# A change to a kernel

A Trainium2 kernel in raw Bass. Each change is traced through the code before it is run; then its result is given, and at the end why.

## The inputs

From the reference program:

~~~python
kernel_name = 'mk_xattn_seq_d4_seqx_r4_62b66b'
~~~

The reference program's inputs, by name, type and shape:

~~~text
x: float32 [4, 512, 256]
ctx_768: float32 [4, 64, 192]
L0_xattn_pre_w1: float32 [192, 256]
L0_xattn_pre_w2: float32 [256, 256]
L0_xattn_norm_w: float32 [4, 256]
L0_xattn_in_proj_w: float32 [4, 1024, 256]
L0_xattn_conv_w: float32 [4, 512, 4]
L0_xattn_conv_b: float32 [4, 512]
L0_xattn_x_proj_w: float32 [4, 48, 512]
L0_xattn_dt_proj_w: float32 [4, 512, 16]
L0_xattn_dt_proj_b: float32 [4, 512]
L0_xattn_A_log: float32 [4, 512, 16]
L0_xattn_D_param: float32 [4, 512]
L0_xattn_out_proj_w: float32 [4, 256, 512]
L0_xattn_final_norm_w: float32 [256]
L1_xattn_ln1_w: float32 [256]
L1_xattn_ln1_b: float32 [256]
L1_xattn_ln2_w: float32 [256]
L1_xattn_ln2_b: float32 [256]
L1_xattn_ln3_w: float32 [256]
L1_xattn_ln3_b: float32 [256]
L1_xattn_sa_qw: float32 [256, 256]
L1_xattn_sa_qb: float32 [256]
L1_xattn_sa_kw: float32 [256, 256]
L1_xattn_sa_kb: float32 [256]
L1_xattn_sa_vw: float32 [256, 256]
L1_xattn_sa_vb: float32 [256]
L1_xattn_sa_pw: float32 [256, 256]
L1_xattn_sa_pb: float32 [256]
L1_xattn_ca_qw: float32 [256, 256]
L1_xattn_ca_qb: float32 [256]
L1_xattn_ca_kw: float32 [256, 192]
L1_xattn_ca_kb: float32 [256]
L1_xattn_ca_vw: float32 [256, 192]
L1_xattn_ca_vb: float32 [256]
L1_xattn_ca_pw: float32 [256, 256]
L1_xattn_ca_pb: float32 [256]
L1_xattn_fc1_w: float32 [1024, 256]
L1_xattn_fc1_b: float32 [1024]
L1_xattn_fc2_w: float32 [256, 1024]
L1_xattn_fc2_b: float32 [256]
L2_xattn_wq1: float32 [256, 1024]
L2_xattn_wk1: float32 [256, 1024]
L2_xattn_wv1: float32 [256, 1024]
L2_xattn_wo1: float32 [1024, 256]
L2_xattn_g1: float32 [256]
L2_xattn_b1: float32 [256]
L2_xattn_wq2: float32 [256, 1024]
L2_xattn_wk2: float32 [192, 1024]
L2_xattn_wv2: float32 [192, 1024]
L2_xattn_wo2: float32 [1024, 256]
L2_xattn_g2: float32 [256]
L2_xattn_b2: float32 [256]
L2_xattn_w_ff: float32 [256, 2048]
L2_xattn_b_ff: float32 [2048]
L2_xattn_w_out: float32 [1024, 256]
L2_xattn_b_out: float32 [256]
L2_xattn_g3: float32 [256]
L2_xattn_b3: float32 [256]
L3_xattn_ln1_g: float32 [256]
L3_xattn_ln1_b: float32 [256]
L3_xattn_ln2_g: float32 [256]
L3_xattn_ln2_b: float32 [256]
L3_xattn_ln3_g: float32 [256]
L3_xattn_ln3_b: float32 [256]
L3_xattn_sa_wq: float32 [256, 1024]
L3_xattn_sa_wk: float32 [256, 1024]
L3_xattn_sa_wv: float32 [256, 1024]
L3_xattn_sa_wo: float32 [1024, 256]
L3_xattn_sa_bo: float32 [256]
L3_xattn_ca_wq: float32 [256, 1024]
L3_xattn_ca_wk: float32 [192, 1024]
L3_xattn_ca_wv: float32 [192, 1024]
L3_xattn_ca_wo: float32 [1024, 256]
L3_xattn_ca_bo: float32 [256]
L3_xattn_ff_w1: float32 [256, 2048]
L3_xattn_ff_b1: float32 [2048]
L3_xattn_ff_w2: float32 [1024, 256]
L3_xattn_ff_b2: float32 [256]
~~~

## The kernel

This version passes the check below. Parts that the changes do not touch are left out, as marked.

~~~python
import numpy as np
import concourse.bass as bass
from concourse import mybir
from contextlib import ExitStack
F32 = mybir.dt.float32
ALU = mybir.AluOpType
ACT = mybir.ActivationFunctionType
AX = mybir.AxisListType
P = 128
D = 256
KD = D // P
NB = 4
CTX = 192
EPS = 1e-5
START = 1
NPRE = 64
S0 = 512
T = NPRE + S0
# ... lines 19 to 23 left out
DS = 16
# ... lines 25 to 44 left out
NJ = 2 * DS
NDA = 4
NUH = 5
SLOT = [j % 5 for j in range(20)] + [j % 4 for j in range(NJ - 20)]
BEFORE = [max(i for i in range(-NJ, j) if SLOT[i % NJ] == SLOT[j]) for j in range(NJ)]
YSEG = [(0, 512), (512, 1024), (1024, HC)]
DSEG = [(0, 0, 512), (0, 512, T), (1, T, 1024), (1, 1024, HC)]
YC = 1536
# ... lines 53 to 60 stand in the diff
         ("cv", 3, 2), ("xz", 4, 0), ("xp", 0, 1), ("dt", 0, 2), ("dt", 1, 0), ("xz", 5, 1), ("xz", 6, 0), ("dt", 2, 1),
         ("dt", 3, 0), ("xz", 7, 1)]
# ... lines 63 to 74 stand in the diff
N_LAST = len(LAST_AT)
def before(n, prep, end):
    return prep * min(n + 1, NU) + end * max(n - 1, 0) + (N_LAST if n == NU else 0)
def mamba_stack(nc, hT, IDENT, ONES, ARENA, prefetch, ident, wa, wb, x_t, ctx_t, pre_w, ones, fin_norm):
    ctx = ExitStack()
    with ctx:
        def sb(name, shape, d=F32):
            return ctx.enter_context(nc.sbuf_tensor(name, shape, d))
# ... lines 83 to 89 left out
        WB = sb("WB", [P, B_COLS])
        FIN = sb("FIN", [P, KD])
        EPSC = sb("EPSC", [P, 1])
        HN = sb("HN", [P, KD, T])
        RSTD = sb("RSTD", [P, T])
        XPAD = ARENA[:, A_COLS:A_COLS + KI * (PAD + T)].rearrange("p (c t) -> p c t", c=KI)
        XS = sb("XS", [P, 2 * KI * T])
        ZS = sb("ZS", [P, 2 * KI * T])
        DT = sb("DT", [P, 2 * KI * T])
        DTX = sb("DTX", [P, 2 * KI * T])
        NEGA = sb("NEGA", [P, 2 * KI * DS])
        ALOG = ARENA[:, A_COLS + KI * (PAD + T):A_COLS + KI * (PAD + T + DS)]
        BCF = ARENA[0:NXP, A_COLS + KI * (PAD + T + DS):A_COLS + KI * (PAD + T + DS) + T]
        DG = sb("DG", [P, KI, DC, P])
        DD = sb("DD", [P, 2, KI, P])
        DV = sb("DV", [P, NL, KI])
        BC = sb("BC", [P, NBB, 2, T])
        bc_rows = nc.dram_tensor("bc_rows", (2, NBC * T), F32, kind="Internal").ap()
        DA = sb("DA", [P, NDA, HC])
        UH = sb("UH", [P, NUH, HC])
        Y = ctx.enter_context(nc.psum_tensor("Y", [P, YC], F32))
        U = ctx.enter_context(nc.psum_tensor("U", [P, YC], F32))
        PAIR = ctx.enter_context(nc.psum_tensor("PAIR", [P, 2, 512], F32))
        PAIRS = [PAIR[:, :, :]] + [ps[:, 0:1024].rearrange("p (a n) -> p a n", a=2) for ps in (Y, U)]
# ... lines 114 to 122 left out
        s_full = step("s_full")
        s_free = step("s_free")
# ... lines 125 to 128 left out
        s_z = step("s_z")
# ... lines 130 to 145 left out
        s_hc = step("s_hc")
# ... lines 147 to 167 left out
        with nc.Block() as block:
            @block.sync
            def _(sp):
                sp.dma_start(ZS[:, 0:2 * 2 * D], pre_w).then_inc(s_prew, 16)
                sp.dma_start(XS[:, 0:2 * NB * NPRE], ctx_t).then_inc(s_prew, 16)
# ... lines 173 to 193 left out
                def load_state(n, j):
                    s = j % DS
                    if j >= NBB or not isinstance(n, int) or n:
                        sp.wait_ge(s_hc, START + n * NJ + j - NBB + 1)
# ... lines 198 to 205 left out
                def body(n, scan, prep, end):
# ... lines 207 to 213 left out
                    if not prep:
# ... lines 215 to 218 left out
                    for j in range(NBB, NJ):
                        load_state(n, j)
                        if j == 14 and end and n % NB == 0:
                            load_b(n)
                    if prep:
# ... lines 224 to 230 left out
            def _(pe):
# ... lines 232 to 256 left out
                    mm.then_inc(s_full, 1)
                w_in = WA[:, A_IN:A_XP].rearrange("p (k m) -> p k m", k=KD)
                w_xp = WA[:, A_XP:A_DTO].rearrange("p (k m) -> p k m", k=KI)
# ... lines 260 to 266 stand in the diff
                    done = [0]
                    def use(kind, i):
                        assert uses[done[0]] == (kind, i)
                        if scan or end:
                            pe.wait_ge(s_free, START + base + done[0])
                        elif first_free(done[0]):
                            pe.wait_ge(s_free, START + first_free(done[0]))
                        elif FIRST[done[0]][2] == 1:
                            pe.wait_ge(s_pact, START + KD)
                        elif FIRST[done[0]][2] == 2:
                            pe.wait_ge(s_pact, START + 2 * KD)
                        done[0] += 1
                    def halves(out_rows, lhs, rhs, start, stop):
                        to = PAIRS[0 if scan or end else FIRST[done[0] - 1][2]]
                        for a in range(2):
                            mm = pe.matmul(to[0:out_rows, a, 0:HT], lhs, rhs(a), start=start, stop=stop)
# ... lines 283 to 285 left out
                    def prep_step(kind, i):
                        use(kind, i)
                        if kind == "ms":
# ... lines 289 to 291 left out
                        if kind == "xz":
# ... lines 293 to 314 left out
                            mm = halves(P, w_dto[:, i * P:(i + 1) * P], cut(BCF[NBC:NXP, :]), True, True)
                        mm.then_inc(s_full, 1)
                    def add_up(j, of):
# ... lines 318 to 323 stand in the diff
                                           start=(s == 0), stop=(s == DS - 1), skip_group_check=True)
                        mm.then_inc(s_y, 1)
                        if s == 0:
                            x = of % 2 * (KI * T) + h * HC
                            for c, a, b in DSEG:
                                pe.matmul(Y[:, a:b], DD[:, of // NB % 2, h * HK + c, :], XS[:, x + a:x + b],
# ... lines 330 to 342 left out
                    if not scan and prep:
                        for kind, i, _ in FIRST:
                            prep_step(kind, i)
                        return
# ... lines 347 to 353 stand in the diff
                                use("fn", i)
                                final_mean(i)
                            else:
                                prep_step(kind, i)
                        if scan and j >= 2:
                            add_up(j - 2, n)
                windows(body)
                pe.wait_ge(s_free, START + ALL)
                final_mean(NB - 1)
            @block.scalar
            def _(act):
# ... lines 365 to 367 left out
                def final_rstd(b, use):
# ... lines 369 to 371 left out
                    act.activation(RSTD[:, 0:S0].rearrange("p (a n) -> p a n", a=2), PAIR[:, :, 0:256], ACT.Ln,
                                   bias=EPSC[:, 0:1]).then_inc(s_free, 1)
                    act.wait_ge(s_free, use)
                    act.activation(RSTD[:, 0:S0], RSTD[:, 0:S0], ACT.Exp, scale=-0.5).then_inc(s_rstd, 1)
                def diagonals(nxt, h):
                    if h == 0:
                        act.wait_ge(s_wa, 16 * (nxt // NB) + 16)
                    for c in range(h * HK, h * HK + HK):
                        for j in range(DC):
                            w = A_CONV + c * DC + j
                            act.activation(DG[:, c, j, :], IDENT[:, :], ACT.Copy, scale=WA[:, w:w + 1])
                        ins = act.activation(DD[:, nxt // NB % 2, c, :], IDENT[:, :], ACT.Copy,
                                             scale=DV[:, nxt // NB, c:c + 1])
                    if h:
                        ins.then_inc(s_dg, 1)
# ... lines 387 to 392 left out
                act.wait_ge(s_pmm, START + 2 * KD)
                for m in range(KD):
                    act.activation(hv[:, m, :, 0:NPRE],
# ... lines 396 to 402 stand in the diff
                    off = npar * (KI * T)
                    hb = (nxt % NB) * T
                    k0 = 6
                    step = [0]
                    def own(ins, wait=True):
                        step[0] += 1
                        ins.then_inc(s_ac, 1)
# ... lines 410 to 412 left out
                    def full(kind, i):
                        at[0] = uses.index((kind, i))
                        act.wait_ge(s_full, START + base + at[0] + 1)
                    def pair():
                        return PAIRS[0 if scan or end else FIRST[at[0]][2]][:, :, 0:HT]
                    def squares():
                        if end:
                            act.wait_ge(s_tail, START + n - 1)
                        if not scan:
# ... lines 422 to 424 left out
                    def prep_read(kind, i):
                        full(kind, i)
                        if kind == "ms":
                            own(act.activation(half(RSTD[:, :]), pair(), ACT.Ln, bias=EPSC[:, 0:1]))
                            act.sem_inc(s_free, 1)
                            act.activation(RSTD[:, :], RSTD[:, :], ACT.Exp, scale=-0.5).then_inc(s_rstd, 1)
                        if kind == "xz" and i < KI:
                            act.activation(half(XPAD[:, i, PAD:PAD + T]), pair(), ACT.Copy).then_inc(s_xi, 1)
                            act.wait_ge(s_xi, START + nxt * KI + i + 1)
                            act.sem_inc(s_free, 1)
                        if kind == "xz" and i >= KI:
                            act.activation(half(ZS[:, bass.ds(off + (i - KI) * T, T)]), pair(), ACT.Copy).then_inc(s_z, 1)
                            act.wait_ge(s_z, START + nxt * KI + i - KI + 1)
                            act.sem_inc(s_free, 1)
                        if kind == "cv":
# ... lines 440 to 442 left out
                            act.sem_inc(s_free, 1)
                        if kind == "xp":
                            if scan:
                                act.wait_ge(s_rows, 16 * nxt)
                            act.activation(half(BCF[:, :]), pair()[0:NXP], ACT.Copy).then_inc(s_bcf, 1)
                            act.wait_ge(s_bcf, START + nxt + 1)
                            act.sem_inc(s_free, 1)
                        if kind == "dt":
                            bias = WA[:, A_DTB + i:A_DTB + i + 1]
                            own(act.activation(half(DT[:, bass.ds(off + i * T, T)]), pair(), ACT.Identity, bias=bias))
                            act.sem_inc(s_free, 1)
# ... lines 454 to 466 left out
                    def stream(m):
                        full("O", m)
                        act.activation(half(hT[:, m, bass.ds(((n - 1) % NB) * T, T)]), pair(), ACT.Copy).then_inc(s_add, 1)
                        act.wait_ge(s_add, START + (n - 1) * KD + m + 1)
                        act.sem_inc(s_free, 1)
                        if m == KD - 1:
                            act.sem_inc(s_tail, 1)
                    def silu_x(part=slice(0, KI)):
# ... lines 475 to 477 left out
                        ins = act.activation(x, x, ACT.Silu)
                        if part.stop == KI:
                            ins.then_inc(s_xs, 1)
                            act.preload_act_table_set("natural_log_exp_and_others" if scan else "softplus")
# ... lines 482 to 486 left out
                    def decay(j, n=n):
# ... lines 488 to 491 left out
                        if j >= NDA or end:
                            act.wait_ge(s_scan, START + n * NJ + j - NDA + 1)
                        for c in range(HK):
                            cc = h * HK + c
                            ins = act.activation(DA[:, j % NDA, c * T + 1:(c + 1) * T],
                                                 DT[:, bass.ds(par * (KI * T) + cc * T + 1, T - 1)], ACT.Exp,
                                                 scale=NEGA[:, bass.ds(par * (KI * DS) + cc * DS + s, 1)])
                        ins.then_inc(s_da, 1)
                    if scan and n:
# ... lines 501 to 504 left out
                    if not scan and prep:
# ... lines 506 to 509 left out
                        for kind, i, _ in FIRST[:HEAD]:
                            prep_read(kind, i)
                            if kind == "ms":
                                diagonals(0, 1)
                                rates()
                            if kind == "cv" and i % KD == KD - 1:
                                silu_x(slice(i + 1 - KD, i + 1))
                        act.wait_ge(s_sp, START + 1)
                        act.wait_ge(s_nega, START + 1)
                        for j in range(NDA):
                            decay(j, 0)
                        for kind, i, _ in FIRST[HEAD:]:
                            prep_read(kind, i)
# ... lines 523 to 533 stand in the diff
                        if scan and j + 2 < NJ and (n or j + 2 >= NDA):
# ... lines 535 to 541 stand in the diff
                                final_rstd(i, START + base + uses.index((kind, i)) + 1)
                            else:
                                prep_read(kind, i)
                    assert not prep or step[0] == k0, step
# ... lines 546 to 550 left out
            def _(pool):
# ... lines 552 to 554 left out
                def body(n, scan, prep, end):
                    if not scan:
                        return
                    for j in range(NJ):
                        pool.wait_ge(s_scan, START + n * NJ + j + 1)
                        if prep or j + 1 < NJ:
                            pool.wait_ge(s_u, START + n * NJ + j + 2)
# ... lines 562 to 566 left out
            def _(dve):
                def final_scale(b):
                    dve.wait_ge(s_rstd, START + NU + b + 1)
                    for k in range(KD):
                        x = hT[:, k, b * T + NPRE:(b + 1) * T]
                        ins = dve.scalar_tensor_tensor(out=x, in0=x, scalar=FIN[:, k:k + 1], in1=RSTD[:, 0:S0],
                                                       op0=ALU.mult, op1=ALU.mult)
                    ins.then_inc(s_fin, 1)
                def body(n, scan, prep, end):
                    par = n % 2
                    nxt = n + 1
                    npar = nxt % 2
# ... lines 579 to 585 stand in the diff
                        for k in range(KD):
                            ins = dve.scalar_tensor_tensor(out=HN[:, k, :], in0=hT[:, k, bass.ds(hb, T)],
                                                           scalar=WA[:, A_NORM + k:A_NORM + k + 1],
                                                           in1=RSTD[:, :], op0=ALU.mult, op1=ALU.mult)
                        ins.then_inc(s_hn, 1)
                    def times_x(of, k):
                        dve.wait_ge(s_sp, START + of * (KI // KD) + k // KD + 1)
                        o = of % 2 * (KI * T) + k * T
                        dve.tensor_tensor(DTX[:, bass.ds(o, KD * T)], DT[:, bass.ds(o, KD * T)], XS[:, bass.ds(o, KD * T)],
                                          ALU.mult).then_inc(s_dt2 if k else s_dt, 1)
                    def drive(j):
                        dve.wait_ge(s_bc[j % NBB], 16 * (n * (NJ // NBB) + j // NBB + 1))
                        if n == 0 and j == 0:
                            dve.wait_ge(s_free, START + max(k + 1 for k in range(N_PREP) if FIRST[k][2] == 2))
                        if j == DS:
                            dve.wait_ge(s_dt2, START + n + 1)
                        if j or end:
                            dve.wait_ge(s_scan, START + n * NJ + j)
# ... lines 604 to 607 left out
                    def recur(j):
                        dve.wait_ge(s_u, START + n * NJ + j + 1)
                        dve.wait_ge(s_da, START + n * NJ + j + 1)
                        if BEFORE[j] >= 0 or end:
                            dve.wait_ge(s_y, START + n * NJ + BEFORE[j] + 1)
                        dve.tensor_tensor_scan(UH[:, SLOT[j], :], DA[:, j % NDA, :], U[:, 0:HC], 0.0,
                                               ALU.mult, ALU.add).then_inc(s_scan, 1)
                    def gate(of, h, at):
                        dve.wait_ge(s_y, START + of * NJ + DS * (h + 1))
                        dve.wait_ge(s_zs, START + of + 1)
                        z = ZS[:, bass.ds(at + h * HC, HC)]
                        dve.tensor_tensor(z, Y[:, 0:HC], z, ALU.mult).then_inc(s_yv, 1)
                    if not scan and prep:
# ... lines 621 to 623 left out
                    if scan:
                        dve.wait_ge(s_dt, START + n + 1)
                    for j in range(NJ):
                        if scan:
                            drive(j)
                            recur(j)
                        if n == 0 and j == 5:
                            times_x(0, KD)
                        if end and j == 2:
# ... lines 633 to 639 stand in the diff
                        if prep and j in DTX_AT:
                            times_x(nxt, DTX_AT[j])
                windows(body)
                final_scale(NB - 1)
CTX_C = CTX
NT = 3
NH = 16
SC = 64
HD = 64
FF = 1024
KF = FF // P
QT = S0 // P
HP = NH // 2
NP = HP
NITS = NB * NP
NN = NITS * QT
HPT = (8, 2, 2)
GATED = (False, True, True)
HW = tuple(P // h for h in HPT)
RG = (32, 64, 64)
NTL = tuple(NH // h for h in HPT)
PPT = tuple(h // 2 for h in HPT)
VW = tuple(min(512, NH * w) for w in HW)
VPB = tuple(QT * NH * w // v for w, v in zip(HW, VW))
VIT = tuple(NP // v for v in VPB)
VBASE = tuple(sum(NB * v for v in VPB[:l]) for l in range(NT + 1))
NAT = 12
ALLT = tuple(NB * t for t in NTL)
TBASE = tuple(sum(ALLT[:l]) for l in range(NT + 1))
V_LNG = 0
V_LNB = V_LNG + 3 * KD
V_BQ = V_LNB + 3 * KD
V_BK = V_BQ + 2 * NP
V_BV = V_BK + 2 * NP
V_BO = V_BV + 2 * NP
# ... lines 675 to 678 left out
O_COLS = NTL[1] * D
# ... lines 680 to 683 left out
    at = {1: job(0, 0, 2), 4: job(0, 0, 3)} if l == 0 else {3: job(l, 0, NB - 1)}
# ... lines 685 to 687 left out
    at = {2: job(l, 1, NB - 1)}
# ... lines 689 to 703 left out
def pj_uses(l):
    uses = [("v", r) for r in range(QT)] + [("q", 0), ("k", 0)]
    for it in range(NITS):
# ... lines 707 to 711 left out
        for q, kind in ((0, "mean"), (1, "var")):
            if it - q in LN_AT[l]:
                uses.append((kind, LN_AT[l][it - q]))
        if more_values(l, it):
            uses.append(("v", it // VIT[l] + QT))
    return uses + [("o", (NB - 1) * KD + m) for m in range(KD)]
PJ = {}
for _l in range(NT):
    for _u in pj_uses(_l):
        PJ[(_l,) + _u] = len(PJ)
PJS = {u: sum(v[1] in ("q", "k", "v", "o") for v in list(PJ)[:i]) for u, i in PJ.items()}
def load_vec(sp, VEC, vecs, s_vec, l):
    if HPT[l] == 2:
# ... lines 725 to 728 left out
    for h in range(HPT[l]):
        of = vecs[l, h % 2 * HD:h % 2 * HD + HW[l], V_BQ + h // 2:V_BO]
        sp.dma_start(VEC[h * HW[l]:(h + 1) * HW[l], l % 2, V_BQ:V_BO - h // 2], of).then_inc(s_vec, 16)
def load_pairs(sp, W, whp, s_w, l, c):
    i = (2 * l + c) * NP
    if HPT[l] == 2:
# ... lines 735 to 737 left out
    of = whp[i:i + NP, :, :].rearrange("n p (k x m) -> p n k x m", k=KD, x=3)
    for x in range(2):
        for t in range(NTL[l]):
            for k in range(KD):
                to = W[:, t * PPT[l], k, x, :].rearrange("p (n j d) -> p n j d", j=2, d=HW[l])
                for j in range(2):
                    heads = of[:, t * PPT[l]:(t + 1) * PPT[l], k, x, j * HD:j * HD + HW[l]]
                    sp.dma_start(to[:, :, j, :], heads).then_inc(s_w, 16)
    for k in range(KD):
        sp.dma_start(W[:, :, k, 2, :], of[:, :, k, 2, :]).then_inc(s_w, 16)
def w_loads(l, c):
    return 16 * (18 * min(2 * l + c + 1, 2) + max(2 * l + c - 1, 0))
def transformer_layers(nc, hT, IDENT, ONES, ARENA, VEC, s_w, s_vec, vecs, whp, wo_d, wff_d, ctx_t, out):
    ctx = ExitStack()
    with ctx:
        def sb(name, shape, d=F32):
            return ctx.enter_context(nc.sbuf_tensor(name, shape, d))
# ... lines 755 to 757 left out
        def step(name):
            steps.append(sem(name))
            return steps[-1]
# ... lines 761 to 767 stand in the diff
        ATT = sb("ATT", [P, NAT, S0])
        KB = sb("KB", [P, NP, NB, P])
        VB = sb("VB", [P, NB, NP, P])
        VP = sb("VP", [P, 8192])
        VT = VP[:, 0:4096].rearrange("p (g r c) -> p g r c", g=2, r=QT)
        PT = VP[:, 4096:8192].rearrange("p (h t j q) -> p h t j q", h=2, t=QT, j=2)
        WFF = VP[:, 0:F_COLS]
        PA = sb("PA", [P, 3072])
# ... lines 776 to 779 left out
        QK = sb("QK", [P, 3072])
        Q = QK[:, 0:1024].rearrange("p (n k) -> p n k", n=2)
        K = QK[:, 1024:3072].rearrange("p (n a k) -> p n a k", n=2, a=2)
        GE = QK[:, 0:1024].rearrange("p (n k) -> p n k", n=2)
        GG = QK[:, 1024:2048].rearrange("p (n k) -> p n k", n=2)
        NMX = sb("NMX", [P, 4, 2])
        SUM = sb("SUM", [P, 4, 2])
        INV = sb("INV", [P, 4, 2])
        CST = sb("CST", [P, 2, 3, 8])
        LSQ = sb("LSQ", [P, 2, KD, S0])
        LRS = sb("LRS", [P, 2, S0])
        PS = ctx.enter_context(nc.psum_tensor("PS", [P, 8, 512], F32))
        B_S, B_T, B_V, B_J = 0, 4, 6, 7
        xv = hT[:, :, :].rearrange("p k (b t) -> p k b t", t=T)[:, :, :, NPRE:T]
        def w_tile(l, x, t, k):
            if HPT[l] == 2:
                return W[:, t, k, x, :]
            return W[:, t * PPT[l], k, x, :]
        def w_rows(l, g, k):
            if HPT[l] == 2:
                return W[:, g * QT:(g + 1) * QT, k, 2, :]
            return W[:, :, k, 2, :].rearrange("p n (j d) -> p n j d", j=2)[:, :, :, 0:HW[l]]
        def as_rows(l, ap):
            ap = ap[:, 0:VW[l]]
            if HPT[l] == 2:
                return ap.rearrange("p (n d) -> p n d", d=P)
            return ap.rearrange("p (n j d) -> p n j d", j=2, d=HW[l])
        def wo_of(l, c):
            return WO[:, c, 0:NTL[l] * D].rearrange("p (h m) -> p h m", h=NTL[l])
# ... lines 809 to 812 left out
        s_ctxd = sem("t_context")
# ... lines 814 to 868 left out
        def stream_at(g):
            l, w, b = g // (3 * NB), g // NB % 3, g % NB
            if w == 0:
                return START + max(l * XADD - (NB - 1 - b) * KD, 0) if l else START
# ... lines 873 to 879 stand in the diff
        with nc.Block() as block:
            @block.sync
            def _(sp):
                for s in steps:
                    sp.sem_inc(s, START)
        with nc.Block() as block:
            @block.sync
            def _(sp):
                def load_w(l, c):
                    if c:
                        sp.wait_ge(s_pj, START + PJS[l, "k", ALLT[l] - 1] + 1)
                        sp.wait_ge(s_pj, START + PJS[l, "v", NB * VPB[l] - 1] + 1)
# ... lines 892 to 895 left out
                def load_wo(l, c):
# ... lines 897 to 900 left out
                    if HPT[l] == 2:
                        sp.dma_start(WO[:, c, :], wo_d[2 * l + c, :, :]).then_inc(s_wo[c], 64)
                        return
                    for h in range(HPT[l]):
                        of = wo_d[2 * l + c, h % 2 * HD:h % 2 * HD + HW[l], :].rearrange("p (t q m) -> p t q m", q=PPT[l], m=D)
# ... lines 906 to 914 stand in the diff
                        load_vec(sp, VEC, vecs, s_vec, 2)
                    load_wo(l, 0)
                    load_wo(l, 1)
# ... lines 918 to 925 left out
                    if l + 1 < NT:
                        load_w(l + 1, 0)
                sp.wait_ge(s_x, START + NT * XADD)
# ... lines 929 to 932 left out
            def _(pool):
                pool.memset(EPSC[:, :], EPS).then_inc(s_zero, 1)
                def zero_blocks():
                    pool.memset(KB[:, :, :, :], 0.0).then_inc(s_kbz, 1)
                    pool.memset(VB[:, :, :, :], 0.0).then_inc(s_kbz, 1)
# ... lines 938 to 944 left out
                def scale_probs(l, it):
# ... lines 946 to 948 left out
                    pool.tensor_tensor(p, p, r.unsqueeze(2).broadcast_to([P, 8, SC]), ALU.mult).then_inc(s_cp, 1)
                pool.memset(VP[:, 0:4096], 0.0).then_inc(s_vz, 1)
                zero_blocks()
                for l in range(NT):
# ... lines 953 to 973 left out
            def _(pe):
# ... lines 975 to 980 left out
                def self_attention(l):
# ... lines 982 to 1020 left out
                    def values(it, half):
# ... lines 1022 to 1024 left out
                        pe.wait_ge(s_vn, START + VBASE[l] + vg * QT + QT)
                        pe.wait_ge(s_at, START + TBASE[l] + tt)
                        for kt in range(QT):
                            for j in range(2):
# ... lines 1029 to 1031 left out
                                mm = pe.matmul(PS[r:r + RG[l], B_V, half * 256:(half + 1) * 256],
                                               VT[:, vg % 2, kt, c:c + RG[l]], PT[:, hh % 2, kt, j, :],
                                               start=(kt == 0 and not (shared and (half or h % 2))),
                                               stop=(kt == QT - 1 and not (shared and h % 2 == 0)), skip_group_check=True)
                        mm.then_inc(s_pv, 1)
                    def finish(b, m):
                        take("o", b * KD + m)
                        pe.wait_ge(s_at, START + TBASE[l] + (b + 1) * NTL[l])
                        pe.wait_ge(s_wo[0], 128 + 64 * l)
                        for t in range(NTL[l]):
                            mm = pe.matmul(PS[:, B_J, :], wo[:, t, m * P:(m + 1) * P], ATT[:, (b * NTL[l] + t) % NAT, :],
                                           start=(t == 0), stop=(t == NTL[l] - 1))
# ... lines 1044 to 1047 left out
                    for r in range(QT):
# ... lines 1049 to 1053 left out
                    for it in range(NITS):
                        tt, last = it // PPT[l], it % PPT[l] == PPT[l] - 1
                        for i in (0, 2):
                            n = it * QT + i
# ... lines 1058 to 1074 left out
                                values(it, 0)
                            if i == 0 and last and tt + 1 < ALLT[l]:
                                project("k", tt + 1)
# ... lines 1078 to 1084 stand in the diff
                        finish(NB - 1, m)
# ... lines 1086 to 1092 stand in the diff
                        if i >= 4:
                            pe.wait_ge(s_cse, START + sg - 3)
# ... lines 1095 to 1105 stand in the diff
                    wo = wo_of(l, 1)
                    def query(tt):
                        b, t = tt // NTL[l], tt % NTL[l]
                        pe.wait_ge(s_hn, START + (3 * l + 1) * NB + b + 1)
                        pe.wait_ge(s_cqr, START + TBASE[l] + tt)
                        for k in range(KD):
                            mm = pe.matmul(PS[:, 0, :], w_tile(l, 0, t, k), HN[:, k, b * S0:(b + 1) * S0],
                                           start=(k == 0), stop=(k == KD - 1))
                        mm.then_inc(s_cq, 1)
                    def scores(it):
                        e, tt = l * NITS + it, it // PPT[l]
                        pe.wait_ge(s_cqr, START + TBASE[l] + tt + 1)
                        pe.wait_ge(s_cx, START + (e - 1 if it >= 2 else l * NITS))
                        for qt in range(QT):
# ... lines 1120 to 1122 left out
                    def turn(it):
# ... lines 1124 to 1126 left out
                        for qt in range(QT):
                            mm = pe.transpose(PS[:, 4 + it % 2, qt * P:(qt + 1) * P], PB[:, it % 2, qt * P:(qt + 1) * P], IDENT[:, :])
                        mm.then_inc(s_ct, 1)
                    def values(it):
                        e, tt = l * NITS + it, it // PPT[l]
                        pe.wait_ge(s_ctr, START + e + 1)
                        if it % PPT[l] == 0:
                            pe.wait_ge(s_ca, START + TBASE[l] + (tt - 1 if tt >= 2 else 0))
                        pe.matmul(PS[:, 6 + tt % 2, :], VB[:, it // NP, it % NP, :], PTC[:, it % 2, :],
                                  start=(it % PPT[l] == 0), stop=(it % PPT[l] == PPT[l] - 1)).then_inc(s_co, 1)
                    def finish(b, m):
# ... lines 1138 to 1143 left out
                        pe.wait_ge(s_ca, START + TBASE[l] + (b + 1) * NTL[l])
                        pe.wait_ge(s_wo[1], 128 + 64 * l)
                        for t in range(NTL[l]):
                            mm = pe.matmul(PS[:, bank, :], wo[:, t, m * P:(m + 1) * P], ATT[:, (b * NTL[l] + t) % NAT, :],
                                           start=(t == 0), stop=(t == NTL[l] - 1))
# ... lines 1149 to 1214 left out
            def _(act):
# ... lines 1216 to 1225 left out
                def self_attention(l):
                    def key(tt):
                        t = tt % NTL[l]
                        act.wait_ge(s_pj, START + PJS[l, "k", tt] + 1)
                        act.wait_ge(s_sc, START + l * NN + max(tt - 1, 0) * PPT[l] * QT)
                        c = V_BK + t * PPT[l]
                        if HPT[l] == 8:
                            act.wait_ge(s_mk, START + 3)
                            for a in range(2):
                                ins = act.activation(K[:, tt % 2, a, :], PS[:, B_J, :], ACT.Identity, bias=BKM[:, a, t:t + 1],
                                                     scale=MASK[:, a:a + 1])
                            ins.then_inc(s_k, 1)
# ... lines 1238 to 1242 left out
                    def value_rows(pc):
                        vg, r = pc // QT, pc % QT
                        act.wait_ge(s_pj, START + PJS[l, "v", pc] + 1)
                        act.wait_ge(s_pv, START + l * 2 * NITS + max(vg - 1, 0) * QT * VIT[l] * 2)
                        to = VT[:, vg % 2, r, :]
                        if HPT[l] == 8:
                            act.wait_ge(s_vz, START + 1)
                            to = to.rearrange("p (n q d) -> p n q d", q=4, d=HW[l])[:, :, 0:4:3, :]
                            act.activation(to, as_rows(l, PS[:, B_J, :]), ACT.Copy).then_inc(s_vn, 1)
                        else:
                            act.activation(to, PS[:, B_J, :], ACT.Copy).then_inc(s_vn, 1)
# ... lines 1254 to 1262 left out
                    for r in range(QT):
# ... lines 1264 to 1267 left out
                    for it in range(NITS):
                        tt, last = it // PPT[l], it % PPT[l] == PPT[l] - 1
                        for i in (0, 2):
                            n = it * QT + i
# ... lines 1272 to 1282 left out
                            if i == 2 and more_values(l, it):
                                value_rows(it // VIT[l] + QT)
                    cross_setup(l)
                def cross_setup(l):
                    act.wait_ge(s_kbz, START + 2 * min(l + 1, 2))
                    for i in range(SETUPS[l]):
                        act.wait_ge(s_cs, START + SBASE[l] + i + 1)
                        src = PS[:, setup_bank(i), :]
                        if i < NTL[l]:
                            for h in range(HPT[l]):
                                of = h * HW[l] // RG[l] * RG[l]
                                r, p, j = slice(of, of + RG[l]), i * PPT[l] + h // 2, h % 2
                                c = V_BK + NP + i * PPT[l]
                                to, of = KB[r, p, :, j * SC:(j + 1) * SC], src[r, 0:NB * SC].rearrange("p (b s) -> p b s", b=NB)
                                if HPT[l] == 8:
                                    ins = act.activation(to, of, ACT.Identity, bias=BKM[r, j, 2 + i:3 + i], scale=MASK[r, j:j + 1])
# ... lines 1299 to 1313 stand in the diff
                        act.wait_ge(s_cx, START + l * NITS + it + 1)
                        act.activation(PB[:, it % 2, :], PB[:, it % 2, :], ACT.Exp).then_inc(s_ce, 1)
                    def turned(it):
# ... lines 1317 to 1319 left out
                        act.activation(PTC[:, it % 2, :], PS[:, 4 + it % 2, :], ACT.Copy).then_inc(s_ctr, 1)
                    def output(it):
                        tt = it // PPT[l]
                        b, t = tt // NTL[l], tt % NTL[l]
                        act.wait_ge(s_co, START + l * NITS + it + 1)
                        if tt >= NAT:
                            act.wait_ge(s_x, START + l * XADD + NB * KD + ((tt - NAT) // NTL[l] + 1) * KD)
                        c = V_BV + NP + t * PPT[l]
                        act.activation(ATT[:, tt % NAT, :], PS[:, 6 + tt % 2, :], ACT.Identity,
                                       bias=VEC[:, l % 2, c:c + 1]).then_inc(s_ca, 1)
                    for at in range(NITS + 5):
                        if 0 <= at - 3 < NITS:
                            turned(at - 3)
                        if 0 <= at - 4 < NITS and (at - 4) % PPT[l] == PPT[l] - 1:
# ... lines 1334 to 1376 left out
            def _(dve):
                dve.wait_ge(s_zero, START + 1)
                def masks():
# ... lines 1380 to 1383 left out
                    of = VEC[:, 0, V_BK:V_BV].rearrange("p (i q) -> p i q", q=PPT[0])[:, :, 0]
                    for a in range(2):
                        dve.tensor_scalar(BKM[:, a, :], of, MASK[:, a:a + 1], None, ALU.mult).then_inc(s_mk, 1)
# ... lines 1387 to 1398 left out
                def norm(g):
# ... lines 1400 to 1408 left out
                    for k in range(KD):
# ... lines 1410 to 1412 left out
                        ins = dve.tensor_scalar(v, v, VEC[:, l % 2, c:c + 1], None, ALU.add)
                    ins.then_inc(s_hn, 1)
                def self_attention(l):
                    def query(tt):
                        c = V_BQ + tt % NTL[l] * PPT[l]
                        dve.wait_ge(s_pj, START + PJS[l, "q", tt] + 1)
                        dve.wait_ge(s_sc, START + l * NN + max(tt - 1, 0) * PPT[l] * QT)
# ... lines 1420 to 1432 left out
                    def copies(n):
                        ng = l * NN + n
                        hh, i = n // 2, n % 2
                        for j in range(2):
# ... lines 1437 to 1439 left out
                            dve.tensor_copy(PT[:, hh % 2, :, j, i * P:(i + 1) * P],
                                            PS[:, B_T + j, :].rearrange("p (t q) -> p t q", t=QT)).then_inc(s_pt, 1)
                    def output(tt):
                        b, t = tt // NTL[l], tt % NTL[l]
                        c = V_BV + t * PPT[l]
                        dve.wait_ge(s_pv, START + l * 2 * NITS + 2 * (tt + 1) * PPT[l])
# ... lines 1446 to 1490 left out
                def cross_attention(l):
                    def query(tt):
                        t = tt % NTL[l]
                        dve.wait_ge(s_cq, START + TBASE[l] + tt + 1)
                        if tt >= 2:
                            dve.wait_ge(s_cc, START + l * NITS + (tt - 1) * PPT[l])
# ... lines 1497 to 1501 left out
                    def shift(it):
# ... lines 1503 to 1508 left out
                        dve.tensor_tensor(split(PB[:, it % 2, :]), split(PS[:, 2 + it % 2, :]),
                                          st.unsqueeze(2).broadcast_to([P, 8, SC]), ALU.subtract).then_inc(s_cx, 1)
# ... lines 1511 to 1577 left out
def build(nc, a, out):
    ctx = ExitStack()
    with ctx:
        hT = ctx.enter_context(nc.sbuf_tensor("stream", [P, KD, NB * T], F32))
        IDENT = ctx.enter_context(nc.sbuf_tensor("ident_sb", [P, P], F32))
        ONES = ctx.enter_context(nc.sbuf_tensor("ONES", [P, P], F32))
        ARENA = ctx.enter_context(nc.sbuf_tensor("ARENA", [P, NP * KD * 3 * P], F32))
        VEC = ctx.enter_context(nc.sbuf_tensor("VEC", [P, 2, V_COLS], F32))
# ... lines 1586 to 1671 left out
~~~

## The check

Each version is built for the chip and then run in the instruction-level simulator with its race detector on. The run must end, and the outputs must be finite and agree with the reference within bounds. A version can fail by a data race, a semaphore race, a deadlock, NaN or inf, wrong values, a read of memory that it has not written, or a refusal by the build. The simulator fills memory that was never written with NaN and refuses most reads of bytes that still belong to an earlier tile.

## Change 1, to the kernel above

~~~diff
--- before.py
+++ after.py
@@ -53,8 +53,11 @@
 PREP_AT = {0: ("ms", 0), 4: ("xz", 0), 5: ("xz", 1), 10: ("xz", 2), 11: ("xz", 3), 12: ("cv", 0), 14: ("cv", 1),
            16: ("xz", 4), 18: ("cv", 2), 20: ("cv", 3), 22: ("xp", 0), 23: ("xz", 5), 24: ("dt", 0), 25: ("dt", 1),
            26: ("dt", 2), 27: ("dt", 3), 28: ("xz", 6), 29: ("xz", 7)}
+SECOND_AT = {**{j: u for j, u in PREP_AT.items() if j > 5}, 6: ("ms", 0), 8: ("xz", 0), 9: ("xz", 1)}
 END_AT = {6: ("O", 0), 8: ("O", 1)}
-SILU_X, SILU_Z = 21, 1
+SILU_X = 21
+def begin(n):
+    return 0 if n else 6
 DTX_AT = {30: 0, 31: KD}
 NBB = 4
 FIRST = [("ms", 0, 0), ("xz", 0, 1), ("xz", 1, 2), ("xz", 2, 0), ("xz", 3, 1), ("cv", 0, 2), ("cv", 1, 0), ("cv", 2, 1),
@@ -63,12 +66,13 @@
 HEAD = FIRST.index(("dt", 1, 0)) + 1
 def first_free(i):
     return max([k + 1 for k in range(i) if FIRST[k][2] == FIRST[i][2]], default=0)
-def window_uses(scan, prep, end):
+def window_uses(n, scan, prep, end):
     if not scan and prep:
         return [u[:2] for u in FIRST]
-    return [u for j in range(NJ) for u in slot_uses(j, scan, prep, end)]
-def slot_uses(j, scan, prep, end):
-    return [at[j] for at, on in ((PREP_AT, prep), (END_AT, end), (LAST_AT, scan and not prep)) if on and j in at]
+    return [u for j in range(NJ) for u in slot_uses(n, j, scan, prep, end)]
+def slot_uses(n, j, scan, prep, end):
+    ahead = PREP_AT if n else SECOND_AT
+    return [at[j] for at, on in ((ahead, prep), (END_AT, end), (LAST_AT, scan and not prep)) if on and j in at]
 LAST_AT = {12: ("fn", 0), 17: ("fn", 1), 22: ("fn", 2)}
 N_PREP = len(PREP_AT)
 N_END = len(END_AT)
@@ -260,7 +264,7 @@
                 w_dto = WA[NBC:NXP, A_DTO:A_NORM]
                 w_out = WB[:, B_OUT:B_D].rearrange("p (k m) -> p k m", k=KI)
                 def body(n, scan, prep, end):
-                    uses, base = window_uses(scan, prep, end), before(n, N_PREP, N_END)
+                    uses, base = window_uses(n, scan, prep, end), before(n, N_PREP, N_END)
                     par = n % 2
                     nxt = n + 1
                     npar = nxt % 2
@@ -318,6 +322,8 @@
                         h, s = j // DS, j % DS
                         if s == 0:
                             pe.wait_ge(s_yv, START + 2 * of + h)
+                        if of == 0 and j == 0:
+                            pe.wait_ge(s_free, START + max(k + 1 for k in range(N_PREP) if FIRST[k][2] == 1))
                         pe.wait_ge(s_hc, START + of * NJ + j + 1)
                         for a, b in YSEG:
                             mm = pe.matmul(Y[:, a:b], IDENT[:, :], UH[:, SLOT[j], a:b],
@@ -347,7 +353,7 @@
                     for j in range(NJ):
                         if end and j < 2:
                             add_up(NJ - 2 + j, n - 1)
-                        for kind, i in slot_uses(j, scan, prep, end):
+                        for kind, i in slot_uses(n, j, scan, prep, end):
                             if kind == "O":
                                 project(i)
                             elif kind == "fn":
@@ -396,7 +402,7 @@
                                    U[:, 512 * m:512 * m + 256].rearrange("p (b t) -> p b t", b=NB),
                                    ACT.Copy).then_inc(s_pact, 1)
                 def body(n, scan, prep, end):
-                    uses, base = window_uses(scan, prep, end), before(n, N_PREP, N_END)
+                    uses, base = window_uses(n, scan, prep, end), before(n, N_PREP, N_END)
                     par = n % 2
                     nxt = n + 1
                     npar = nxt % 2
@@ -523,11 +529,11 @@
                         assert step[0] == k0, step
                         return
                     for j in range(NJ):
-                        if prep and j == 0:
+                        if prep and j == begin(n):
                             squares()
                         if prep and j == SILU_X:
                             silu_x()
-                        if scan and j == SILU_Z:
+                        if scan and j == begin(n) + 1:
                             silu_z()
                         if not prep and j + 1 in LAST_AT and scan:
                             final_squares(LAST_AT[j + 1][1])
@@ -535,7 +541,7 @@
                             decay(j + 2)
                         if prep and j in (2, 3) and nxt % NB == 0:
                             diagonals(nxt, j - 2)
-                        for kind, i in slot_uses(j, scan, prep, end):
+                        for kind, i in slot_uses(n, j, scan, prep, end):
                             if kind == "O":
                                 stream(i)
                             elif kind == "fn":
@@ -579,7 +585,7 @@
                     off = npar * (KI * T)
                     hb = (nxt % NB) * T
                     eoff = par * (KI * T)
-                    uses, base = window_uses(scan, prep, end), before(n, N_PREP, N_END)
+                    uses, base = window_uses(n, scan, prep, end), before(n, N_PREP, N_END)
                     def norm():
                         dve.wait_ge(s_rstd, START + nxt + 1)
                         dve.wait_ge(s_wa, 16 * (nxt // NB) + 16)
@@ -633,7 +639,7 @@
                             gate(n - 1, 1, off)
                         if scan and j == 17:
                             gate(n, 0, eoff)
-                        if prep and j == 3:
+                        if prep and j == (3 if n else begin(n)):
                             norm()
                         if scan and not prep and j - 1 in LAST_AT:
                             final_scale(LAST_AT[j - 1][1])
@@ -761,7 +767,7 @@
         EPSC = sb("EPSC2", [P, 1])
         MASK = sb("MASK", [P, 2])
         BKM = sb("BKM", [P, 2, 4])
-        CTXD = sb("CTXD", [P, KD, NB, 2, SC])
+        CTXD = sb("CTXD", [P, KD, NB, SC])
         W = ARENA[:, 0:NP * KD * 3 * P].rearrange("p (n k x m) -> p n k x m", n=NP, k=KD, x=3)
         WO = sb("WO", [P, 2, O_COLS])
         HN = sb("HN2", [P, KD, NB * S0])
@@ -873,7 +879,7 @@
             return START + l * XADD + (w - 1) * NB * KD + (b + 1) * KD
         def row(l, it, j):
             return head_of(l, it, j) % HPT[l] * HW[l] // RG[l] * RG[l]
-        SETUPS = tuple(NTL[l] + NB * VPB[l] // QT for l in range(NT))
+        SETUPS = tuple(NTL[l] + NB // 2 * VPB[l] // QT for l in range(NT))
         SBASE = tuple(sum(SETUPS[:l]) for l in range(NT + 1))
         def setup_bank(i):
             return i % 4
@@ -906,9 +912,7 @@
                         sp.dma_start(WO[h * HW[l]:(h + 1) * HW[l], c, 0:NTL[l] * D].rearrange("p (t m) -> p t m", m=D),
                                      of[:, :, h // 2, :]).then_inc(s_wo[c], 16)
                 load_vec(sp, VEC, vecs, s_vec, 1)
-                for a in range(2):
-                    sp.dma_start(CTXD[:, :, :, a, :].rearrange("p k b s -> p (k b) s"),
-                                 ctx_t.rearrange("p (k b s) -> p (k b) s", k=KD, b=NB)).then_inc(s_ctxd, 16)
+                sp.dma_start(CTXD[:, :, :, :].rearrange("p k b s -> p (k b s)"), ctx_t).then_inc(s_ctxd, 16)
                 for l in range(NT):
                     if l == 2:
                         sp.wait_ge(s_x, START + XADD)
@@ -1078,7 +1082,7 @@
                             if i == 2 and more_values(l, it):
                                 value_rows(it // VIT[l] + QT)
                             turn(n + 1)
-                    cross_setup(l, 0, 6)
+                    cross_setup(l, 0, min(6, SETUPS[l]))
                     values(NITS - 1, 1)
                     cross_setup(l, 6, SETUPS[l])
                     for m in range(KD):
@@ -1086,7 +1090,7 @@
                 def cross_setup(l, of, to):
                     pe.wait_ge(s_w, w_loads(l, 1))
                     if of == 0:
-                        pe.wait_ge(s_ctxd, 32)
+                        pe.wait_ge(s_ctxd, 16)
                         pe.wait_ge(s_p, START + 2 * (l + 1) * NN)
                     for i in range(of, to):
                         sg = SBASE[l] + i
@@ -1095,11 +1099,11 @@
                         if i < NTL[l]:
                             for k, r in ((0, P), (1, CTX_C - P)):
                                 mm = pe.matmul(PS[:, setup_bank(i), 0:NB * SC].rearrange("p (b s) -> p b s", b=NB),
-                                               w_tile(l, 1, i, k)[0:r], CTXD[0:r, k, :, 0, :], start=(k == 0), stop=(k == 1))
+                                               w_tile(l, 1, i, k)[0:r], CTXD[0:r, k, :, :], start=(k == 0), stop=(k == 1))
                         else:
-                            g, b = (i - NTL[l]) // NB, (i - NTL[l]) % NB
+                            g, b = (i - NTL[l]) // (NB // 2), (i - NTL[l]) % (NB // 2) * 2
                             for k, r in ((0, P), (1, CTX_C - P)):
-                                mm = pe.matmul(as_rows(l, PS[:, setup_bank(i), :]), CTXD[0:r, k, b, :, :].rearrange("p a s -> p (a s)"),
+                                mm = pe.matmul(as_rows(l, PS[:, setup_bank(i), :]), CTXD[0:r, k, b:b + 2, :].rearrange("p b s -> p (b s)"),
                                                w_rows(l, g, k)[0:r], start=(k == 0), stop=(k == 1))
                         mm.then_inc(s_cs, 1)
                 def cross_attention(l):
@@ -1299,15 +1303,14 @@
                                 else:
                                     ins = act.activation(to, of, ACT.Identity, bias=VEC[r, l % 2, c:c + 1])
                         else:
-                            g, b = (i - NTL[l]) // NB, (i - NTL[l]) % NB
-                            for j in range(2):
-                                r = slice(j * SC, (j + 1) * SC)
-                                for q in range(PPT[l]):
-                                    h = 2 * q + j
-                                    of = src[r, 0:VW[l]].rearrange("p (t c) -> p t c", c=P)[:, :, h * HW[l]:(h + 1) * HW[l]]
-                                    to = VB[r, b, :, :].rearrange("p (t q) c -> p t q c", q=PPT[l])
-                                    ins = act.activation(to[:, g * (VW[l] // P):(g + 1) * (VW[l] // P), q, h * HW[l]:(h + 1) * HW[l]],
-                                                         of, ACT.Copy)
+                            g, b0 = (i - NTL[l]) // (NB // 2), (i - NTL[l]) % (NB // 2) * 2
+                            tiles = slice(g * (VW[l] // P), (g + 1) * (VW[l] // P))
+                            for b in (b0, b0 + 1):
+                                of = src[(b - b0) * SC:(b - b0 + 1) * SC, 0:VW[l]].rearrange("p (t c) -> p t c", c=P)
+                                for h in range(HPT[l]):
+                                    j, c = h % 2, slice(h * HW[l], (h + 1) * HW[l])
+                                    to = VB[j * SC:(j + 1) * SC, b, :, :].rearrange("p (t q) c -> p t q c", q=PPT[l])
+                                    ins = act.activation(to[:, tiles, h // 2, c], of[:, :, c], ACT.Copy)
                         ins.then_inc(s_cse, 1)
                 def cross_attention(l):
                     def exps(it):
~~~

### Trace

1. Hunks in order.
- Constants: `SECOND_AT`, a window-0 schedule; `begin(n)` replaces `SILU_Z`.
- `window_uses`/`slot_uses` take `n`; PE, ACT and DVE call them with it.
- `add_up`: a new PE wait on `s_free` before the first write of `Y`.
- ACT: `squares()` and `silu_z()` move to j=6 and j=7 in window 0.
- DVE: `norm()` moves from j=3 to j=6 in window 0.
- `CTXD` loses its duplicate axis; `SETUPS` uses `NB // 2`; one DMA, so `s_ctxd` 32 becomes 16; `cross_setup` covers `min(6, SETUPS[l])`.
- PE value setup projects two batches per matmul; ACT scatters the result into `VB` by batch and head.

2. Schedule counts. `PREP_AT` has 18 entries; those with j > 5 are 15, plus 6, 8, 9, so `SECOND_AT` has 18. `slot_uses` is walked by j, so the dict's order does not matter: ms, xz0, xz1, xz2 and so on, the same sequence as before. `before(0, ...)` is 18 and `before(1, ...)` is 36, both still matched. `END_AT` shares slots 6 and 8, but `end * max(n - 1, 0)` shows end uses start with window 1. No overlap.

3. Does `if n` break where n is not a plain integer? The passing ACT body already evaluates `(n or j + 2 >= NDA)` on the same object, so `begin(n)` asks nothing new. The prologue (n = -1) takes `FIRST` before reaching `slot_uses`.

4. PSUM reuse at the start of window 0. Earlier, PE's ms at j=0 waited `START + base + 0` = START+18, so every prologue pair had been read before `add_up(0)` wrote `Y`. That wait has moved to j=6, while `add_up(0)` is issued at j=2. The new line waits `max(k + 1 ... FIRST[k][2] == 1)`. The `FIRST` positions with 1 are 1, 4, 7, 10, 13, 15, 17, so it waits START+18. `PAIRS[1]` is `Y`, so all ACT reads of it have finished. `U` (index 2, last at position 11) is guarded by DVE's `drive(0)` at START+12. `PAIR` is next written at j=6 behind START+18.

5. What else did the old ms wait order for PE? `add_up(0)` also reads `DD`, `XS`, `UH`. `UH` is ordered by `s_hc`, which PE waits for. `DD` and `DG` come from the same `diagonals` under `s_dg`; `XS` is the operand of the prologue's projection. Those PE waits are in left-out lines (293 to 314), but both tensors are consumed in the prologue, or written before the last prologue reads that START+18 covers on ACT's in-order queue. Nothing printed is left uncovered.

6. Can window 0 deadlock round ms? Follow each queue.
- ACT: decays 0..3 are in the prologue. j=2 gives decay(4), j=5 gives decay(7), which waits scan 3. At j=6: squares, decay(8), which waits scan 4, then the ms read.
- PE: at j=5 `add_up(3)` waits `s_hc` 4, which needs Pool step 3, which needs `s_u` 5, that is `drive(4)`. At j=6 ms waits for squares.
- DVE: `recur(6)` needs decay(6) (ACT j=4) and `BEFORE[6]` = 1, so `add_up(1)` (PE j=3). `times_x(0, KD)` at j=5 needs the second softplus, from the prologue's dt 2 and 3. Then `norm()` waits for `s_rstd`.
None of these needs norm, so ms completes and norm runs.

7. After norm: PE at j=7 does `add_up(5)`, needing `drive(6)`, issued before norm. At j=8 xz0 waits for norm, then `add_up(6)` needs `drive(7)`. DVE `recur(7)` needs decay(7); `recur(9)` needs `add_up(4)`, which PE issues at j=6 after ms. ACT j=7 runs `silu_z` and decay(9); j=8 decay(10) waits scan 6. The chain keeps moving. A middle slot, j=16, and the last, j=29, use unchanged entries.

8. Is `silu_z` still early enough? `gate(0, 0)` runs at DVE j=17 and waits `s_zs` START+1; ACT signals at j=7. The z halves for window 1 go to the other parity, from j=16. `RSTD` and `HN` are rewritten later than before; ACT's rewrite still precedes `s_rstd`, and norm follows that.

9. Setup counts. HPT (8,2,2) gives NTL (2,8,8), VW (256,512,512), VPB (4,8,8). `NB // 2 * VPB // QT` is 2, 4, 4, so SETUPS are 4, 12, 12 and SBASE is 0, 4, 16, 28. For l=0, i = 2, 3 gives g=0, b=0, 2. For l=1, i = 8..11 gives (0,0), (0,2), (1,0), (1,2). Every batch and group appears once. PE and ACT both count through `SBASE[l] + i`. Bank reuse: i=4 waits `sg - 3`, exactly the completion of i=0. For l=0 the second call is `range(6, 4)`, empty, after six becomes four in the first. Later readers of `s_cse` are in left-out lines; no fixed count is printed.

10. Value matmul. The stationary operand `CTXD[0:r, k, b:b + 2, :]` is r by 128, contiguous, r = 128 or 64. Output row 64*(b-b0)+s holds batch b, key s. The key matmul reads [r, 4, 64] contiguously, as shape demands. The DMA moves 128 x 512 elements from `ctx_t`, which also fills `XS[:, 0:512]` in a 2-D view; one increment of 16 meets the wait of 16.

11. ACT scatter. For l=0, h=5: j=1, q=2, columns 80..95, into `VB[64:128, b, t*4+2, 80:96]` from rows of batch b. The old code had h = 2q+j with the same columns and the same target; only the source rows changed from the duplicate to the batch's own half. Shapes: [64, 2, 16] for l=0, [64, 4, 64] for l=1. Tiles 0:4 and 4:8 cover t.

12. Legality: the read may start at partition 0 and the write at 64, or the reverse. Is that legal for ACT? The Trainium skill's SBUF page says an operand is its own start address with a shared channel count, so input and output starts are separate fields; both are 0 or 64 with 64 channels, on quadrant boundaries. The skill states no equality rule for one input and one output. This is the least certain operand.

13. Ordering of `VB`: the zeroed off-diagonal blocks are never written, since the set of targets is unchanged; `s_kbz` still guards it. Layer 2's overwrites follow `s_cs` from PE matmuls issued after layer 1's value matmuls, and the skill's tensor page says matmuls complete in program order. `s_cse` rides the last activation, on a FIFO engine.

14. Weighing: no fault was found. The riskiest new access is PE's early write of `Y` in window 0, closed by `pe.wait_ge(s_free, START + max(...))` = START+18; next is the partition-shifting copy. `CTXD` shrinks by 2 KiB per partition. The forecast is that the version passes.

Verdict before the run: it passes the check (chance of passing: 86 in 100).

### Result

The version passed the check.

## Why change 1 passed

A near version failed with a data race:

~~~text
PsumBankConflict: PSUM bank conflict (core 0): Activation READ(Y) and the earlier PE WRITE(Y) both use PSUM bank 0, partitions 0-31, and nothing orders them: the earlier instruction is PE instruction #100 and engine Activation is only synchronized with PE instructions through #92.
Prior Instruction I-1364 :  PE Matmult wait:S[s_hc]>=3 out=[dt.float32@Y_set:[[1536, 128], [1, 512]]] in=[dt.float32@UH_set+1152:[[5760, 128], [1, 512]], dt.float32@ident_sb_set:[[128, 128], [1, 128]]] start_tensor_calc=False stop_tensor_calc=False tile_size=(128, 128) tile_position=(0, 0) 
[cut]
~~~

From that version to this one:

~~~diff
--- before.py
+++ after.py
@@ -323,4 +323,6 @@
                         if s == 0:
                             pe.wait_ge(s_yv, START + 2 * of + h)
+                        if of == 0 and j == 0:
+                            pe.wait_ge(s_free, START + max(k + 1 for k in range(N_PREP) if FIRST[k][2] == 1))
                         pe.wait_ge(s_hc, START + of * NJ + j + 1)
                         for a, b in YSEG:
~~~

Moving window 0's `("ms", 0)` from slot 0 to slot 6 also moves PE's wait for START+18 on `s_free`. That wait had kept `add_up(0)`, issued at j=2, from writing `Y` while ACT still read prologue pairs there: `PAIRS[1]` is `Y`. ACT runs decays 0 to 3 before the reads in `FIRST[HEAD:]`, three of which (positions 13, 15, 17) use index 1, so scans can feed `add_up` before the last of them ends. PE's own prologue waits, `first_free(15)` = 14 and `first_free(17)` = 16, already place the reads of positions 13 and 15 before `add_up(0)` in its queue; the read left exposed is that of position 17, `("xz", 7)`.

The line that holds is `pe.wait_ge(s_free, START + max(k + 1 for k in range(N_PREP) if FIRST[k][2] == 1))`. Its maximum is 18, so every `Y` read is done, and PE's in-order queue covers later adds.

The near version lacks only that wait. Its message names an Activation READ(Y) and I-1364, which waits `s_hc`>=3 and so is `add_up(1)` of window 0, both on PSUM bank 0, partitions 0-31. The cut message does not name the read; by the `first_free` waits, of the prologue's reads of `Y` only that of position 17 can be it.

The deciding rule, that two engines on one bank and quadrant must be ordered, comes from the message and the Trainium skill's PSUM page, which calls such a collision an error on the chip (not run).

The trace in hindsight. The forecast was right. Step 4 decided it: START+18 before the first write of `Y`, with START+12 guarding `U`; both recount. 

Step 5 rests partly on left-out PE waits for `DD`, `DG` and `XS`, step 6 on the unseen softplus for `times_x(0, KD)`, step 8 on the unseen body of `silu_z`. The pass settles these for the checker, and with them step 12's doubt on the partition-shifting ACT copy; on the chip that copy is not run. Step 10 noted that `ctx_t` is 2-D; the build accepted the DMA.

To carry over. When a schedule change moves a semaphore wait later on an in-order engine, list every access that the wait also ordered, PSUM buffers shared under another name (`PAIRS` and `Y`) included, and find the line that now orders each one.
